# A change to a kernel

A Trainium2 kernel in raw Bass. Each change is traced through the code before it is run; then its result is given, and at the end why.

## The inputs

From the reference program:

~~~python
kernel_name = 'mk_flamingo_gated_d2_seqx_r8_46d71f'
~~~

The reference program's inputs, by name, type and shape:

~~~text
x: float32 [8, 100, 256]
ctx_512: float32 [8, 1444, 64]
g_xattn: float32 [2]
g_ffn: float32 [2]
L0_xattn_Wq: float32 [256, 256]
L0_xattn_Wkv_expand: float32 [512, 64]
L0_xattn_Wout: float32 [256, 256]
L0_ffn_router_w: float32 [8, 256]
L0_ffn_gate_up_proj: float32 [8, 256, 1024]
L0_ffn_down_proj: float32 [8, 512, 256]
L0_ffn_shared_gate_w: float32 [256, 512]
L0_ffn_shared_up_w: float32 [256, 512]
L0_ffn_shared_down_w: float32 [512, 256]
L1_xattn_Wq: float32 [2048, 256]
L1_xattn_w_kc_q: float32 [16, 128, 192]
L1_xattn_w_kc_kv: float32 [16, 128, 64]
L1_xattn_W_qr: float32 [16, 192, 64]
L1_xattn_W_kr: float32 [16, 64, 64]
L1_xattn_Wo: float32 [256, 2048]
L1_ffn_ln1_w: float32 [256]
L1_ffn_ln2_w: float32 [256]
L1_ffn_Wq: float32 [256, 4096]
L1_ffn_Wk: float32 [256, 512]
L1_ffn_Wv: float32 [256, 512]
L1_ffn_Wo: float32 [4096, 256]
L1_ffn_Wr: float32 [256, 32]
L1_ffn_expert_bias: float32 [32]
L1_ffn_Wg: float32 [32, 256, 128]
L1_ffn_Wu: float32 [32, 256, 128]
L1_ffn_Wd: float32 [32, 128, 256]
L1_ffn_Wsg: float32 [256, 128]
L1_ffn_Wsu: float32 [256, 128]
L1_ffn_Wsd: float32 [128, 256]
~~~

## The kernel

This version passes the check below. Parts that the changes do not touch are left out, as marked.

~~~python
import concourse.bass as bass
from concourse import mybir
from contextlib import ExitStack
fp32 = mybir.dt.float32
fp32r = mybir.dt.float32r
bf16 = mybir.dt.bfloat16
u32 = mybir.dt.uint32
ALU = mybir.AluOpType
ACT = mybir.ActivationFunctionType
AX = mybir.AxisListType
def flamingo(nc, a, out, scratch, sorted_x, sorted_y):
    P = 128
    B, S, D = a["ctx_T"].shape[0], a["rope_q"].shape[2], a["xT"].shape[0]
    T = B * S
    NC = D // P
    HALF = T // 2
    HB = B // 2
    SK, DC = a["ctx_T"].shape[2], a["ctx_T"].shape[1] // 2
# ... lines 19 to 27 left out
    H1 = a["L1_xattn_w_kc_qT"].shape[1]
    QB = a["L1_xattn_w_kc_qT"].shape[2]
    QH = QB // 2
# ... lines 31 to 33 left out
    HQ = H1 * S
# ... lines 35 to 46 left out
    with ctx:
# ... lines 48 to 52 left out
        hT = sb("hT", [P, NC, T])
# ... lines 54 to 76 left out
        zerof = sb("zerof", [P, D])
# ... lines 78 to 80 left out
        PS = ctx.enter_context(nc.psum_tensor("PS", [P, 8, 512], fp32))
        st = ExitStack()
        wq0T = sb("wq0T", [P, NC, D], stack=st)
        wo0T = sb("wo0T", [P, NC, D], stack=st)
        wkv0T = sb("wkv0T", [DC, 2 * D], stack=st)
        c0T = sb("c0T", [DC, T], stack=st)
        q0T = sb("q0T", [P, NC, T], stack=st)
        k0T = sb("k0T", [P, NC, T], stack=st)
        v0 = sb("v0", [S, B, D], stack=st)
# ... lines 90 to 92 left out
        att0 = dict(D=sb("d0", [S, 3, HPC, S], stack=st), P=sb("p0", [S, 2, HPC, S], stack=st),
                    T=sb("pt0", [S, 2, HPC, S], stack=st), mx=sb("mx0", [S, 2, HPC], stack=st),
# ... lines 95 to 129 left out
        htok = sb("htok", [S, B, D], stack=st)
        xs = sb("xs", [P, 4, D], stack=st)
# ... lines 132 to 135 left out
        yt = sb("yt", [P, 4, D], stack=st)
        back = sb("back", [S, B, D], stack=st)
# ... lines 138 to 141 left out
        wsd = sb("wsd", [P, SL0, D], stack=st)
        wdn = sb("wdn", [P, E0, SL0, D], stack=st)
# ... lines 144 to 146 left out
        HI = 4
        w2p = sb("w2p", [P, H1 // 2, D], stack=st)
        qs = sb("qs", [P, B, H1, S], fp32r, stack=st)
# ... lines 150 to 153 left out
        kcosN = sb("kcosN", [KP, KT, DC], stack=st)
        ksinN = sb("ksinN", [KP, KT, DC], stack=st)
        kvn = sb("kvn", [KP, 2, KT, DC], stack=st)
        kvs = rstd[0:KP, 0:KT * DC].rearrange("p (t d) -> p t d", d=DC)
        st2 = ExitStack()
        wqhT = sb("wqhT", [P, 2, HI, NC, P], stack=st2)
        kcq = sb("kcq", [P, 2, HI, QB], stack=st2)
        wqrT = sb("wqrT", [DC, 2, HI, 2, QH], stack=st2)
        wkrT = sb("wkrT", [DC, 2, HI, 2, DC], stack=st2)
        wohT = sb("wohT", [P, 2, HI, D], stack=st2)
        kckv = sb("kckv", [P, 2, HI, DC], stack=st2)
        wp = sb("wp", [QH, H1, 2, P], stack=st2)
        ropeq = sb("ropeq", [QH, 4, S], stack=st2)
        qhk = sb("qhk", [P, 2, HALF], stack=st2)
        qlo = sb("qlo", [P, 2, HALF], fp32r, stack=st2)
        rp = sb("rp", [QH, 2, 4, HALF], stack=st2)
        rr = sb("rr", [QH, 2, 2, HALF], stack=st2)
# ... lines 171 to 173 left out
        kl2 = sb("kl2", [DC + 2, 2, SK], fp32r, stack=st3)
        qm2 = sb("qm2", [DC + 2, 2, HQ], fp32r, stack=st3)
        prob = sb("prob", [KP, RING, 2, GC], stack=st3)
        ones = sb("ones", [KP, DC], stack=st3)
        keep = sb("keep", [DC + 2, 1], stack=st3)
# ... lines 179 to 182 left out
        accp = [t.rearrange("p (g n) -> p g n", g=2) for t in (xc[0:KP, 0], hT[0:KP, 1])]
        accd = xc[0:KP, 1].rearrange("p (g n) -> p g n", g=2)
        craw, crec, csum = sq[:, 0, 0:GC], sq[:, 0, GC:2 * GC], sq[:, 1, 0:GC]
        cx = hT[:, 0].rearrange("p (j s) -> p j s", s=S)
# ... lines 187 to 197 left out
        wo2 = sb("wo2", [P, HG, D], stack=st2)
        wqh = sb("wqh", [P, NC, HG * P], fp32r, stack=st2)
        wql = sb("wql", [P, NC, HG * P], fp32r, stack=st2)
        woh = sb("woh", [P, HG, D], fp32r, stack=st2)
        wol = sb("wol", [P, HG, D], fp32r, stack=st2)
# ... lines 203 to 254 left out
        xa = {k: sem(f"xa_{k}") for k in ("rope", "f", "fe", "fd", "qh", "qhe", "qb", "rp", "rr", "qp",
# ... lines 256 to 261 left out
        XQ = 2 * H1
        fs.update(hs=xa["qh"], wqh=xa["qhi"], wql=xa["qlo"], woh=xa["qhe"], wol=xa["qst"], ol=xa["qb"])
# ... lines 264 to 270 left out
        NA = H1 // HI
# ... lines 272 to 288 left out
        def unit_columns(m):
            return slice(m * P, m * P + P) if m < MT - 1 else slice(HQ - P, HQ)
# ... lines 291 to 302 left out
        def half(h):
            return slice(h * HALF, (h + 1) * HALF)
        def toks(b):
            return slice(b * S, (b + 1) * S)
        @block.sync
        def _(sp):
# ... lines 309 to 325 left out
            sp.dma_start(sorted_x.rearrange("(n p) d -> p n d", p=P), zerof[:, None, :].to_broadcast([P, NT, D])).then_inc(ms0["zero"], 16)
# ... lines 327 to 342 left out
                if halves:
                    sp.dma_start(m["wf"][:, slot, 4, :], down[:, 0, :]).then_inc(ld, 16)
                    sp.dma_start(m["wf"][:, slot, 5, :], down[:, 1, :]).then_inc(ld, 16)
                else:
                    sp.dma_start(m["wf"][:, slot, 4:6, :], down).then_inc(ld, 16)
            m1 = moe1
            for w, src in ((wsg, "L0_ffn_shared_gate_w"), (wsu, "L0_ffn_shared_up_w"), (wsd, "L0_ffn_shared_down_w")):
                sp.dma_start(w[:], a[src].rearrange("(c p) n -> p c n", p=P)).then_inc(ms0["wsh"], 16)
            for e in range(E0):
                sp.dma_start(wdn[:, e], dn0[e]).then_inc(ms0["wdn"], 16)
            end_stage(sp, ST_N1)
            def load_tile(i):
                sp.dma_start(xs[:, i % 4, :], sorted_x[i * P:(i + 1) * P, :]).then_inc(ms0["ld"][i % 4], 16)
            def store_tile(i):
                sp.wait_ge(ms0["ye"], i + 1)
                sp.dma_start(sorted_y[i * P:(i + 1) * P, :], yt[:, i % 4, :]).then_inc(ms0["st"][i % 4], 16)
            sp.wait_ge(ms0["sc"], 16 * B)
            for i in range(4):
                load_tile(i)
            for i in range(NT):
                if i + 4 < NT:
                    sp.wait_ge(ms0["xt"], i + 1)
                    load_tile(i + 4)
                store_tile(i)
            end_stage(sp, ST_MOE0)
            for n in range(4):
                sp.dma_start(ropeq[:, n, :], a["rope_q"][n]).then_inc(xa["rope"], 16)
            def load_folds(t):
                hs, j, ld = slice(t * HI, (t + 1) * HI), t % 2, xl["ldf"][t % 2]
                sp.dma_start(wqrT[:, j].rearrange("r h c q -> r h (c q)"), a["L1_xattn_W_qrT"][:, hs, :]).then_inc(ld, 16)
                sp.dma_start(wkrT[:, j].rearrange("r h c q -> r h (c q)"), a["L1_xattn_W_krT"][:, hs, :]).then_inc(ld, 16)
                sp.dma_start(wohT[:, j], a["L1_xattn_WoT"][:, hs, :]).then_inc(ld, 16)
                sp.dma_start(kckv[:, j], a["L1_xattn_w_kc_kvT"][:, hs, :]).then_inc(ld, 16)
            def load_queries(t):
                hs, j, ld = slice(t * HI, (t + 1) * HI), t % 2, xl["ldq"][t % 2]
                sp.dma_start(wqhT[:, j].rearrange("p h c k -> p h (c k)"), a["L1_xattn_WqT"][:, hs, :]).then_inc(ld, 16)
                sp.dma_start(kcq[:, j], a["L1_xattn_w_kc_qT"][:, hs, :]).then_inc(ld, 16)
            for t in range(2):
                load_folds(t)
                load_queries(t)
            end_stage(sp, ST_N2)
            def load_turned(b):
                sp.dma_start(krt[:], a["ctx_T"][b]).then_inc(xb["ldt"], 16)
                sp.dma_start(ksw1[:], a["ctx_Tswap"][b]).then_inc(xb["ldt"], 16)
# ... lines 387 to 400 stand in the diff
            for b in range(-1, B):
                if b + 2 < B:
                    sp.wait_ge(xb["kl"], 3 * (b + 2))
                    load_turned(b + 2)
                if 0 <= b < B - 1:
                    sp.wait_ge(xb["nrot"], 3 * (b + 1))
                    if b > 0:
                        sp.wait_ge(xb["pv"], 4 * b)
                    load_values(b + 1)
                if b + 1 < B:
                    sp.wait_ge(xb["free"], slots_before_rows(b + 1))
                    for r, src in ((DC, nmh), (DC + 1, nml)):
                        row = qm2.bitcast(fp32)[r:r + 1, (b + 1) % 2, :]
                        body, tail = src.bitcast(fp32)[0:MT - 1, :], src.bitcast(fp32)[MT - 1:MT, MT * P - HQ:P]
                        sp.dma_start(row[:, 0:(MT - 1) * P].rearrange("o (m n) -> o m n", n=P), body).then_inc(xb["qm"], 16)
                        sp.dma_start(row[:, (MT - 1) * P:HQ], tail).then_inc(xb["qm"], 16)
            end_stage(sp, ST_XB)
            sp.dma_start(wk2[:], a["L1_ffn_Wk"].rearrange("(c p) n -> p c n", p=P)).then_inc(fs["ldk"], 16)
            sp.dma_start(wv2[:], a["L1_ffn_Wv"].rearrange("(c p) n -> p c n", p=P)).then_inc(fs["ldk"], 16)
            for n in range(2):
                sp.dma_start(rope2[:, n, :], a["rope_f"][n]).then_inc(fs["ldk"], 16)
            wq2_d = a["L1_ffn_Wq"].rearrange("(c p) n -> p c n", p=P)
            wo2_d = a["L1_ffn_Wo"].rearrange("(g h p) n -> g p h n", p=P, h=HG)
            def load_wq2(t):
                sp.dma_start(wq2[:], wq2_d[:, :, t * (HG * P):(t + 1) * (HG * P)]).then_inc(fs["ldq"], 16)
            def load_wo2(t):
                sp.dma_start(wo2[:], wo2_d[t]).then_inc(fs["ldo"], 16)
            load_wq2(0)
            load_wo2(0)
            for t in range(ST_N3, ST_F):
                end_stage(sp, t)
            for t in range(1, G2):
                sp.wait_ge(fs["wql"], XQ + t * HG)
                load_wq2(t)
                sp.wait_ge(fs["wol"], XQ + t * HG)
                load_wo2(t)
            end_stage(sp, ST_F)
            wg1 = a["L1_ffn_Wg"].rearrange("e (c p) n -> e p c n", p=P)
            wu1 = a["L1_ffn_Wu"].rearrange("e (c p) n -> e p c n", p=P)
            wd1 = a["L1_ffn_Wd"].rearrange("e p (m n) -> e p m n", n=P)
            def load_routing(v, j):
                sp.dma_start(m1["wb"][:, j, :], scratch[bass.ds(v + E0, 1), :].to_broadcast([P, T])).then_inc(ms1["ld"][j], 16)
            def load1(it, first):
                for j in range(4):
# ... lines 445 to 461 left out
            for n in range(2 * NC):
                sp.wait_ge(done, n + 1)
                sp.dma_start(out_d[n // 2][:, half(n % 2)], xT[:, n // 2, half(n % 2)]).then_inc(stored, 16)
# ... lines 465 to 467 left out
        def _(pool):
            pool.memset(ident[:], 0.0).then_inc(made, 1)
            pool.memset(mean_w[:], 1.0 / D).then_inc(made, 1)
# ... lines 471 to 501 left out
            def normalise(m, n0, u):
# ... lines 503 to 505 left out
                pool.tensor_tensor(m["P"][:, u % 2], m["D"][:, u % 3],
# ... lines 507 to 552 left out
            def rotate_turned(b, n):
                g, k = n // 3, n % 3
                cols = slice(SEG[g][0], SEG[g][0] + SEG[g][1])
# ... lines 556 to 560 left out
                elif k == 1:
# ... lines 562 to 565 left out
            def rotate_values(b, k):
# ... lines 567 to 571 left out
                elif k == 1:
# ... lines 573 to 576 left out
            for u in range(2 * H1):
# ... lines 578 to 584 left out
                elif u in (25, 27, 29):
# ... lines 586 to 591 left out
            pool.affine_select(out=keep[:], in_=keep[:], compare_op=ALU.is_ge, fill=0.0, base=DC - 1,
# ... lines 593 to 632 left out
            def low_query_weights(m):
                v = slice(m % HG * P, (m % HG + 1) * P)
# ... lines 635 to 666 left out
        def _(act):
# ... lines 668 to 680 left out
            def norm(t, src):
                n = 2 * SQUARES.index(t)
                act.activation(warm[:, n:n + 1] if n < 8 else warm[:, 1:2], epsc[:, 0:1], ACT.Sqrt)
                for h in range(2):
# ... lines 685 to 689 left out
                    act.activation(sq[:, :, half(h)], inp[:, :, half(h)], ACT.Square).then_inc(ns["sq"], 1)
# ... lines 691 to 693 left out
            for c in range(NC):
                for h in range(2):
                    act.wait_ge(p0["q"], c * 2 + h + 1)
                    act.activation(q0T[:, c, half(h)], PS[:, c * 2 + h, 0:HALF], ACT.Copy).then_inc(p0["qe"], 1)
            for b in range(0, B, 2):
                act.wait_ge(p0["v"], b // 2 + 1)
                act.activation(v0[:, b:b + 2, :], PS[0:S, b // 2, :].rearrange("p (b n) -> p b n", b=2),
                               ACT.Copy)
            end_stage(act, ST_PROJ0)
            def exps(m, n0, u, scale):
                act.wait_ge(at["sub"], n0 + u + 1)
                act.activation(m["D"][:, u % 3], m["D"][:, u % 3], ACT.Exp, scale=scale).then_inc(at["exp"], 1)
            def keep_transposed(m, n0, u):
# ... lines 707 to 709 left out
                act.activation(m["T"][:, u % 2].rearrange("p (k h) s -> p k (h s)", k=2), PS[0:S, 4:6, 0:4 * S],
                               ACT.Copy).then_inc(at["pte"], 1)
            def keep0(u):
                act.wait_ge(at["pv"], u + 1)
                act.activation(o0T[:, u % NC, toks(u // NC)], PS[:, 6 + u % 2, 0:S], ACT.Copy).then_inc(at["pve"], 1)
# ... lines 715 to 728 left out
            for b in range(B):
                act.wait_ge(ro0["tt"], b // 2 + 1)
                act.activation(htok[:, b, :], PS[0:S, 4 + b // 2, (b % 2) * D:(b % 2 + 1) * D], ACT.Copy,
# ... lines 732 to 737 left out
            def keep_tokens(i):
# ... lines 739 to 741 left out
                act.activation(xsT[:, i % 2].rearrange("p c n -> p (c n)"), PS[:, 4 * (i % 2) + 3, 0:D], ACT.Copy).then_inc(ms0["xe"], 1)
# ... lines 743 to 746 left out
                act.activation(sgt[:, i % 2], PS[:, 4 * (i % 2), 0:I0], ACT.Silu).then_inc(ms0["sg"], 1)
            def keep_hidden(i):
                act.wait_ge(ms0["at"], i + 1)
                if i >= 2:
                    act.wait_ge(ms0["y"], i - 1)
                act.activation(actT[:, i % 2].rearrange("p j n -> p (j n)"), PS[:, 4 * (i % 2) + 2, 0:I0], ACT.Copy).then_inc(ms0["ae"], 1)
            for k in range(SL0):
                shared_gate(k, (1, 3)[k % 2])
            keep_tokens(0)
            for i in range(NT):
                tile_gate(i)
                if i >= 1:
                    keep_hidden(i - 1)
                if i + 1 < NT:
                    keep_tokens(i + 1)
            shared_gate(SL0, 0)
            keep_hidden(NT - 1)
            for k in range(1, SL0):
                shared_gate(SL0 + k, 4 * (k % 2))
            end_stage(act, ST_MOE0)
            norm("n2", None)
            end_stage(act, ST_N2)
            def high_weights(m, ms, v, slot, turn, first, each):
                act.wait_ge(ms["ld"][slot], turn * each)
                if not first:
                    act.wait_ge(ms["d"], 2 * v - 6)
                act.activation(m["wh"][:, slot], m["wf"][:, slot], ACT.Copy).then_inc(ms["whi"], 1)
            def gate(m, ms, n, k, first):
                act.wait_ge(ms["gu"], n + 1)
                if not first:
                    act.wait_ge(ms["act"], n - 1)
                act.activation(m["sg"][:, k % 2], PS[:, 2 * (k % 2), 0:HALF], ACT.Silu).then_inc(ms["sg"], 1)
            def high_act(m, ms, n, k, first, ready="aw"):
                act.wait_ge(ms[ready], n + 1)
                if not first:
                    act.wait_ge(ms["d"], n - 3)
                act.activation(m["ah"][:, k % 4], m["act"][:, k % 4], ACT.Copy).then_inc(ms["ah"], 1)
            def slices(m, ms, va, count, first, each, turn0, begin=0, final=False):
                for j in range(begin, count):
                    v = va + j
                    for q in range(2):
                        k = 2 * j + q
                        n = 2 * va + k
                        gate(m, ms, n, k, first and k < 2)
                        if not (first and k == 0):
# ... lines 792 to 806 stand in the diff
                    dst = qs[:, (u % 2) * HB:(u % 2) * HB + HB, u // 2, :]
                    act.activation(dst[0:DC], PS[0:DC, 6 + u % 2, 0:HALF].rearrange("p (b s) -> p b s", s=S), ACT.Copy).then_inc(xa["qhi"], 1)
                    if u >= 2:
                        act.wait_ge(xa["qst"], u - 1)
                    act.activation(qlo[DC:P, u % 2], PS[DC:P, 6 + u % 2, 0:HALF], ACT.Copy).then_inc(xa["qlo"], 1)
            end_stage(act, ST_XA)
            def high_keys(b, g):
                cols = slice(SEG[g][0], SEG[g][0] + SEG[g][1])
                act.wait_ge(xb["rot"], 9 * b + 3 * g + 3)
                if b >= 2:
                    act.wait_ge(xb["s"], SP_ * (b - 1))
                act.activation(kth[:, b % 2, cols], krt[:, cols], ACT.Copy).then_inc(xb["kth"], 1)
            def high_queries(b):
                if b >= 2:
                    act.wait_ge(xb["s"], SP_ * (b - 1))
                if b == 0:
                    act.wait_ge(xb["z"], 3)
                act.activation(qm2[:, b % 2], qs[0:DC + 2, b].rearrange("p h s -> p (h s)"), ACT.Copy,
                               scale=keep[:, 0:1]).then_inc(xb["q2"], 1)
            def probabilities(b, s):
                n, k = b * SP_ + s, key_rows(s % KT)
                act.wait_ge(xb["s"], n + 1)
                if n >= RING:
                    m = n - RING
                    i, t = m // KT, m % KT
                    act.wait_ge(xb["pv"], m // 6 + 1)
                    if ADDS[t] is None:
                        act.wait_ge(xb["ad"], 3 * i + (2 if t == KT - 1 else 1))
                    else:
                        act.wait_ge(xb["ap"], 8 * i + ADDS[t])
                act.activation(prob[0:k, n % RING], PS[0:k, 2 * (n % 2):2 * (n % 2) + 2, 0:GC], ACT.Exp).then_inc(xb["ex"], 1)
            def keep_context(i):
                act.wait_ge(xb["pv"], 2 * i + 2)
                if i >= 1:
                    act.wait_ge(xb["cx"], i)
                act.activation(craw, PS[:, 7, 0:GC], ACT.Copy).then_inc(xb["raw"], 1)
            def keep_sums(i, k):
                act.wait_ge(xb["fill"], k + 1)
                if i >= 1:
                    act.wait_ge(xb["inv"], 4 * i)
                act.activation(csum, PS[:, 4 + k % 3, 0:GC], ACT.Copy).then_inc(xb["sums"], 1)
            high_keys(0, 0)
            high_queries(0)
            high_keys(0, 1)
# ... lines 851 to 874 left out
            for n in range(2 * G2):
# ... lines 876 to 878 left out
                for lo, hi in ((slice(0, H), slice(H, P)), (slice(H, P), slice(0, H))):
                    act.activation(ksw[lo, n % 4], PS[hi, n, 0:HALF], ACT.Copy).then_inc(fs["kw"], 1)
            for b in range(B):
                act.wait_ge(fs["v"], b + 1)
                act.activation(v2[:, b, :], PS[0:S, b, :], ACT.Copy).then_inc(fs["ve"], 1)
            def swap_queries(n):
# ... lines 885 to 888 left out
                act.activation(qsw[0:H, n % 2], PS[H:P, bank, 0:HALF], ACT.Copy).then_inc(fs["qw"], 1)
                act.activation(qsw[H:P, n % 2], PS[0:H, bank, 0:HALF], ACT.Copy).then_inc(fs["qw"], 1)
# ... lines 891 to 893 left out
            def keep_turned2(v):
# ... lines 895 to 897 left out
                act.activation(pt2[:, v % 2], PS[0:S, 2, 0:4 * S], ACT.Copy).then_inc(at["pte"], 1)
            def keep_values2(v):
# ... lines 900 to 906 left out
                act.activation(o2h[:, y % 3, :, b % HB, :], PS[:, 3, 0:4 * S].rearrange("p (h s) -> p h s", s=S),
                               ACT.Copy).then_inc(at["pve"], 1)
            def high_query_weights(m):
                g, n = m // HG, m % HG
                v = slice(n * P, (n + 1) * P)
# ... lines 912 to 914 left out
                act.activation(wqh[:, :, v], wq2[:, :, v], ACT.Copy).then_inc(fs["wqh"], 1)
            def high_output_weights(m):
# ... lines 917 to 920 left out
                act.activation(woh[:, h], wo2[:, h], ACT.Copy).then_inc(fs["woh"], 1)
# ... lines 922 to 941 left out
            act.activation(moe1["hh"][:], h1[:], ACT.Copy).then_inc(ms1["hh"], 1)
            act.wait_ge(ms1["ld"][0], 48)
            act.activation(moe1["wh"][:, 0], moe1["wf"][:, 0], ACT.Copy).then_inc(ms1["whi"], 1)
            act.wait_ge(ro2["lg"], 1)
            act.activation(sc2[:], PS[0:S, 0, 0:B * E1].rearrange("p (b e) -> p b e", e=E1), ACT.Sigmoid).then_inc(ro2["sig"], 1)
            for h in range(2):
                act.wait_ge(ro2["t"], h + 1)
                act.activation(rT2[:, half(h)], PS[0:E1, 2 + h, 0:HALF], ACT.Copy).then_inc(ro2["te"], 1)
# ... lines 950 to 961 left out
        def _(dve):
            def centre(t, src):
                for h in range(2):
                    dve.wait_ge(ns["mean"], 2 * ROOTS.index(t) + h + 1)
                    dve.tensor_tensor(xc[:, :, half(h)], src[:, :, half(h)],
# ... lines 967 to 972 left out
            def scale(t, src, dst, w=None):
                r, bank = 2 * ROOTS.index(t), 6 if t == "r0" else 4
                for h in range(2):
                    dve.wait_ge(ns["bc"], r + h + 1)
                    if w is None:
                        last = dve.tensor_tensor(dst[:, :, half(h)], src[:, :, half(h)],
# ... lines 979 to 981 left out
                    else:
                        if t == "r0":
                            dve.wait_ge(ns["ms"], 3 + h)
                        for c in range(NC):
                            dve.scalar_tensor_tensor(dst[:, c, half(h)], src[:, c, half(h)], ln_w[:, w, c:c + 1],
# ... lines 987 to 993 left out
            norm("n0", xT, hT)
            end_stage(dve, ST_N0)
            for c in range(NC):
                for h in range(2):
                    dve.wait_ge(p0["k"], c * 2 + h + 1)
                    dve.tensor_copy(k0T[:, c, half(h)], PS[:, 4 + c * 2 + h, 0:HALF])
            end_stage(dve, ST_PROJ0)
            def shift(m, n0, u):
# ... lines 1002 to 1007 left out
                dve.tensor_tensor(m["D"][:, u % 3].rearrange("p (k h) s -> p k h s", k=2), banks,
                                  m["mx"][:, u % 2].rearrange("p (k h) -> p k h", k=2)[:, :, :, None].to_broadcast([S, 2, 4, S]),
                                  ALU.subtract).then_inc(at["sub"], 1)
            def inverse_sum(m, n0, u):
                dve.wait_ge(at["exp"], n0 + u + 1)
                dve.tensor_reduce(m["mx"][:, u % 2], m["D"][:, u % 3], AX.X, ALU.add).then_inc(at["sum"], 1)
# ... lines 1014 to 1023 left out
            def residual(done, base, gcol):
                for c in range(NC):
                    for h in range(2):
                        if done is not None:
                            dve.wait_ge(done, c * 2 + h + 1)
                        dve.scalar_tensor_tensor(xT[:, c, half(h)], PS[:, base + 2 * c + h, 0:HALF], gates[:, gcol:gcol + 1],
                                                 xT[:, c, half(h)], ALU.mult, ALU.add)
# ... lines 1031 to 1033 left out
            norm("n1", xT, hT)
# ... lines 1035 to 1085 left out
            def keep_output(i):
# ... lines 1087 to 1089 left out
                dve.tensor_copy(yt[:, i % 4, :], PS[:, 4 * (i % 2) + 3, D:2 * D]).then_inc(ms0["ye"], 1)
            def moe_residual(h, bank, ready, count):
                dve.wait_ge(ready, count)
                for c in range(NC):
                    dve.scalar_tensor_tensor(xT[:, c, half(h)], PS[:, bank + c, 0:HALF], gates[:, 2:3], xT[:, c, half(h)],
                                             ALU.mult, ALU.add).then_inc(ms0["res"], 1)
            for k in range(SL0):
                shared_product(k, (2, 7)[k % 2])
            moe_residual(0, 4, ms0["sd"], SL0)
            for i in range(NT):
                tile_product(i)
                if i >= 2:
                    keep_output(i - 2)
            shared_product(SL0, 1)
            keep_output(NT - 2)
            shared_product(SL0 + 1, 5)
            keep_output(NT - 1)
            for k in range(2, SL0):
                shared_product(SL0 + k, 4 * (k % 2) + 1)
            moe_residual(0, 6, ms0["cb"], 1)
            moe_residual(1, 2, ms0["cb"], 2)
            end_stage(dve, ST_MOE0)
            norm("n2", xT, hT)
            end_stage(dve, ST_N2)
            def product(m, ms, n, k, first, slot=None, q=None):
                dve.wait_ge(ms["sg"], n + 1)
                if not first:
                    dve.wait_ge(ms["d"], n - 3)
                if slot is None:
                    dve.tensor_tensor(m["act"][:, k % 4], m["sg"][:, k % 2], PS[:, 2 * (k % 2) + 1, 0:HALF], ALU.mult).then_inc(ms["act"], 1)
                else:
                    dve.tensor_tensor(m["aw"][:, k % 2], m["sg"][:, k % 2], PS[:, 2 * (k % 2) + 1, 0:HALF], ALU.mult).then_inc(ms["act"], 1)
                    dve.wait_ge(ms["act"], n + 1)
                    dve.tensor_tensor(m["act"][:, k % 4], m["aw"][:, k % 2], m["wb"][:, slot, half(q)], ALU.mult).then_inc(ms["aw"], 1)
            def low_act(m, ms, n, k):
                dve.wait_ge(ms["ah"], n + 1)
                dve.tensor_tensor(m["al"][:, k % 4], m["act"][:, k % 4], m["ah"][:, k % 4].bitcast(fp32),
                                  ALU.subtract).then_inc(ms["al"], 1)
            def slices(m, ms, va, count, first, weighted, begin=0):
                for j in range(begin, count):
                    for q in range(2):
                        k = 2 * j + q
                        n = 2 * va + k
                        product(m, ms, n, k, first and k < 4, j % 4 if weighted else None, q)
# ... lines 1134 to 1145 stand in the diff
                        dve.wait_ge(xa["rr"], 2 * u - 2)
                    bl = 2 + 2 * (u % 2)
                    lo = PS[0:QH, bl, 0:HALF].rearrange("p (b s) -> p b s", s=S)
                    hi = PS[0:QH, bl + 1, 0:HALF].rearrange("p (b s) -> p b s", s=S)
                    o = [rp[:, u % 2, n].rearrange("p (b s) -> p b s", s=S) for n in range(4)]
                    dve.tensor_tensor(o[0], lo, cosl, ALU.mult).then_inc(xa["rp"], 1)
                    dve.tensor_tensor(o[1], hi, sinl, ALU.mult).then_inc(xa["rp"], 1)
                    dve.tensor_tensor(o[2], hi, cosh, ALU.mult).then_inc(xa["rp"], 1)
                    dve.tensor_tensor(o[3], lo, sinh, ALU.mult).then_inc(xa["rp"], 1)
                w = u - 2
                if w >= 0:
                    dve.wait_ge(xa["qlo"], w + 1)
                    dst = qs[:, (w % 2) * HB:(w % 2) * HB + HB, w // 2, :]
                    dve.tensor_tensor(dst[DC:P], PS[DC:P, 6 + w % 2, 0:HALF].rearrange("p (b s) -> p b s", s=S),
                                      qlo[DC:P, w % 2].bitcast(fp32).rearrange("p (b s) -> p b s", s=S),
                                      ALU.subtract).then_inc(xa["qst"], 1)
            end_stage(dve, ST_XA)
            slot, freed = iter(range(1 << 20)), iter(range(1, 1 << 20))
            def low_keys(b, g):
                cols = slice(SEG[g][0], SEG[g][0] + SEG[g][1])
                dve.wait_ge(xb["kth"], 3 * b + g + 1)
                dve.tensor_tensor(kl2[0:DC, b % 2, cols], krt[0:DC, cols], kth[0:DC, b % 2, cols].bitcast(fp32),
                                  ALU.subtract).then_inc(xb["kl"], 1)
            def maximum(u):
                k, g, m = next(slot), u // MT, u % MT
                dve.wait_ge(xb["fill"], k + 1)
                dve.tensor_reduce(mx3[:, m, g:g + 1], PS[:, 4 + k % 3, 0:SEG[g][1]], AX.X, ALU.max).then_inc(xb["free"], 1)
                return next(freed)
            def negative_maxima(b, k):
                dve.wait_ge(xb["free"], k)
                dve.tensor_reduce(nmx[:], mx3[:], AX.X, ALU.max, negate=True).then_inc(xb["nmx"], 1)
            def maxima_rows(b):
                k = next(slot)
                dve.wait_ge(xb["fill"], k + 1)
                if b >= 1:
                    dve.wait_ge(xb["qm"], 64 * b)
                dve.tensor_copy(nmh[:], PS[0:MT, 4 + k % 3, 0:P]).then_inc(xb["nmh"], 1)
                dve.wait_ge(xb["nmh"], b + 1)
                dve.tensor_tensor(nml[:], PS[0:MT, 4 + k % 3, 0:P], nmh[:].bitcast(fp32), ALU.subtract).then_inc(xb["free"], 1)
                next(freed)
            def add_probabilities(i, s):
                if s == 8:
                    n = i * KT + 7
                    dve.wait_ge(xb["ex"], n + 1)
                    dve.tensor_tensor(accd, prob[:, (n - 4) % RING], prob[:, n % RING], ALU.add).then_inc(xb["ad"], 1)
                elif s == 0:
# ... lines 1192 to 1215 left out
            dve.memset(kl2[DC:DC + 2].bitcast(fp32), 1.0).then_inc(xb["one"], 1)
# ... lines 1217 to 1266 left out
            def split_inputs(h):
                dve.tensor_copy(h1h[:, :, half(h)], h1[:, :, half(h)]).then_inc(fs["hs"], 1)
                dve.wait_ge(fs["hs"], XQ + 2 * h + 1)
                dve.tensor_tensor(h1l[:, :, half(h)], h1[:, :, half(h)], h1h[:, :, half(h)].bitcast(fp32),
                                  ALU.subtract).then_inc(fs["hs"], 1)
            split_inputs(0)
            for n in range(2 * G2):
                k_ = kr[:, n // 2, half(n % 2)].rearrange("p (b s) -> p b s", s=S)
# ... lines 1275 to 1303 left out
            def add_outputs(x, c):
                dve.wait_ge(fs["o"], 3 * x + c + 2)
                r = R[:, c, half(x % 2)]
# ... lines 1307 to 1360 left out
            for c in range(NC):
                for h in range(2):
                    n = 2 * c + h
                    dve.scalar_tensor_tensor(xT[:, c, half(h)], PS[:, 4 + n, 0:HALF], gates[:, 3:4], xT[:, c, half(h)],
# ... lines 1365 to 1367 left out
        def _(pe):
# ... lines 1369 to 1380 left out
            def norm(t, src):
                n = 2 * SQUARES.index(t)
                if src is not None:
                    for h in range(2):
                        for c in range(NC):
                            last = mm(PS[:, h, 0:HALF], mean_w[:], src[:, c, half(h)], start=(c == 0), stop=(c == NC - 1))
# ... lines 1387 to 1398 left out
            for c in range(NC):
                for h in range(2):
                    for i in range(NC):
                        last = mm(PS[:, c * 2 + h, 0:HALF], wq0T[:, i, c * P:(c + 1) * P], hT[:, i, half(h)],
                                  start=(i == 0), stop=(i == NC - 1))
                    last.then_inc(p0["q"], 1)
            for c in range(NC):
                for h in range(2):
                    mm(PS[:, 4 + c * 2 + h, 0:HALF], wkv0T[:, c * P:(c + 1) * P], c0T[:, half(h)],
                       start=True, stop=True).then_inc(p0["k"], 1)
            for b in range(0, B, 2):
                pe.wait_ge(p0["qe"], b // 2 + 1)
                for i in range(2):
                    last = mm(PS[0:S, b // 2, i * D:(i + 1) * D], c0T[:, toks(b + i)], wkv0T[:, D:2 * D], start=True, stop=True)
# ... lines 1413 to 1449 left out
            for c in range(NC):
                for h in range(2):
                    for i in range(NC):
                        last = mm(PS[:, c * 2 + h, 0:HALF], wo0T[:, i, c * P:(c + 1) * P], o0T[:, i, half(h)],
# ... lines 1454 to 1468 left out
            for b in range(B):
                for c in range(NC):
                    last = mm(PS[0:S, 0, b * E0:(b + 1) * E0], hT[:, c, toks(b)], rwT[:, c, :], start=(c == 0), stop=(c == NC - 1))
            last.then_inc(ro0["lg"], 1)
            for b in range(B):
                for c in range(NC):
                    last = pe.transpose(PS[0:S, 4 + b // 2, (b % 2) * D + c * P:(b % 2) * D + (c + 1) * P], hT[:, c, toks(b)], ident[:])
# ... lines 1476 to 1487 left out
            def shared_hidden(n, h, bg, bu):
                k = n % SL0
                for w, bank in ((wsg, bg), (wsu, bu)):
                    for c in range(NC):
                        last = mm(PS[:, bank, 0:HALF], w[:, c, k * P:(k + 1) * P], hT[:, c, half(h)], start=(c == 0), stop=(c == NC - 1))
# ... lines 1493 to 1522 left out
            def tile_down(i, e):
# ... lines 1524 to 1526 left out
                for j in range(SL0):
                    rhs = wdn[:, bass.ds(e, 1), j, :].rearrange("p o n -> p (o n)")
                    last = mm(PS[:, 4 * (i % 2) + 3, D:2 * D], actT[:, i % 2, j, :], rhs, start=(j == 0), stop=(j == SL0 - 1))
# ... lines 1530 to 1569 left out
            tile_down(NT - 1, tile_expert[NT - 1])
            pe.wait_ge(ms0["ae"], NT)
            pe.wait_ge(ms0["ye"], NT - 1)
            for k in range(SL0):
                shared_down(SL0 + k, 2, stop=False)
                if k + 2 < SL0:
                    shared_hidden(SL0 + k + 2, 1, *((0, 1), (4, 5))[k % 2])
            pe.wait_ge(ms0["ye"], NT)
            combine(0, 6, True)
            combine(1, 2, False)
            end_stage(pe, ST_MOE0)
            norm("n2", xT)
            end_stage(pe, ST_N2)
            def split3(out_, wh, wl, mh, ml, start, stop):
                mm(out_, wh, mh, start=start, stop=False)
                mm(out_, wh, ml, start=False, stop=False)
                return mm(out_, wl, mh, start=False, stop=stop)
            def hidden(m, ms, n, k, j, v, q, first):
                if q == 0:
                    pe.wait_ge(ms["wlo"], v + 1)
                if not first:
                    pe.wait_ge(ms["act"], n - 1)
                for t in range(2):
                    for c in range(NC):
                        last = split3(PS[:, 2 * (k % 2) + t, 0:HALF], m["wh"][:, j % 4, 2 * t + c], m["wl"][:, j % 4, 2 * t + c],
                                      m["hh"][:, c, half(q)], m["hl"][:, c, half(q)], c == 0, c == NC - 1)
                last.then_inc(ms["gu"], 1)
            def down(m, ms, n, k, j, q, stop=False):
                pe.wait_ge(ms["al"], n + 1)
                for c in range(NC):
                    last = split3(PS[:, 4 + 2 * c + q, 0:HALF], m["wh"][:, j % 4, 4 + c], m["wl"][:, j % 4, 4 + c],
                                  m["ah"][:, k % 4], m["al"][:, k % 4], False, stop)
                last.then_inc(ms["d"], 1)
            def slices(m, ms, va, count, first, final=False):
                for j in range(count):
                    for q in range(2):
                        k = 2 * j + q
                        n = 2 * va + k
                        hidden(m, ms, n, k, j, va + j, q, first and k < 2)
                        if not (first and k < 2):
                            down(m, ms, n - 2, k - 2, (j - 1) % 4, q)
                if final:
                    for q in range(2):
                        down(m, ms, 2 * (va + count - 1) + q, 2 * (count - 1) + q, count - 1, q, stop=True)
# ... lines 1614 to 1650 stand in the diff
                                  start=True, stop=True)
                    last.then_inc(xa["qb"], 1)
# ... lines 1653 to 1664 stand in the diff
                k = len(held)
                if k >= 3:
                    pe.wait_ge(*held[k - 3])
                held.append(emptied_by)
                return 4 + k % 3
            freed = iter(range(1, 1 << 20))
            def queries_keys(b, u):
                g, m = u // MT, u % MT
                cols, keys = unit_columns(m), slice(SEG[g][0], SEG[g][0] + SEG[g][1])
                if m == 0:
                    pe.wait_ge(xb["kth"], 3 * b + g + 1)
                    pe.wait_ge(xb["kl"], 3 * b + g + 1)
                if u == 0:
                    pe.wait_ge(xb["one"], 1)
                    pe.wait_ge(xb["q2"], b + 1)
                bank = PS[:, next_slot((xb["free"], next(freed))), 0:SEG[g][1]]
                mm(bank, qs[:, b].rearrange("p h s -> p (h s)")[:, cols], kth[:, b % 2, keys], start=True, stop=False)
                mm(bank, qm2[:, b % 2, cols], kl2[:, b % 2, keys], start=False, stop=True).then_inc(xb["fill"], 1)
            def maxima_turned(b):
                k = next_slot((xb["free"], next(freed)))
                pe.wait_ge(xb["nmx"], b + 1)
                pe.transpose(PS[0:MT, k, 0:P], nmx[:], ident[:]).then_inc(xb["fill"], 1)
            def scores(b, s):
                n, hp, t = b * SP_ + s, s // KT, s % KT
                keys = slice(t * KP, t * KP + key_rows(t))
                if s == 0:
                    pe.wait_ge(xb["qm"], 64 * (b + 1))
                if n >= 2:
                    pe.wait_ge(xb["ex"], n - 1)
                for g in range(2):
                    mm(PS[0:key_rows(t), 2 * (n % 2) + g, 0:GC], kth[:, b % 2, keys],
                       qs[:, b, 8 * hp + 4 * g:8 * hp + 4 * g + 4].rearrange("p h s -> p (h s)"), start=True, stop=False)
                for g in range(2):
                    last = mm(PS[0:key_rows(t), 2 * (n % 2) + g, 0:GC], kl2[:, b % 2, keys],
                              qm2[:, b % 2, (2 * hp + g) * GC:(2 * hp + g + 1) * GC], start=False, stop=True)
                last.then_inc(xb["s"], 1)
            def values(c):
                b, i = c // 4, c // 2
                if c % 4 == 0:
                    pe.wait_ge(xb["nrot"], 3 * (b + 1))
                if c % 2 == 0 and i >= 1:
                    pe.wait_ge(xb["raw"], i)
                pe.wait_ge(xb["ex"], 6 * c + 6)
                for n in range(6 * c, 6 * c + 6):
                    t = n % KT
                    for g in range(2):
                        last = mm(PS[g * DC:g * DC + DC, 7, 0:GC], kvn[0:key_rows(t), b % 2, t], prob[0:key_rows(t), n % RING, g],
                                  start=(t == 0), stop=(t == KT - 1))
                last.then_inc(xb["pv"], 1)
            def probability_sums(i):
                k = next_slot((xb["sums"], i + 1))
                pe.wait_ge(xb["ad"], 3 * i + 3)
                for g in range(2):
                    last = mm(PS[g * DC:g * DC + DC, k, 0:GC], ones[:], accd[:, g], start=True, stop=True)
                last.then_inc(xb["fill"], 1)
            def project(b):
                k = next_slot((xb["free"], next(freed)))
                pe.wait_ge(xb["cx"], 2 * b + 2)
                for c in range(NC):
                    for p in range(H1 // 2):
                        last = mm(PS[:, k, c * S:(c + 1) * S], w2p[:, p, c * P:(c + 1) * P], cx[:, p], start=(p == 0), stop=(p == H1 // 2 - 1))
# ... lines 1726 to 1752 left out
            for n in range(2 * G2):
                g, q = n // 2, n % 2
                for c in range(NC):
                    last = mm(PS[:, n, 0:HALF], wk2[:, c, g * P:(g + 1) * P], h1[:, c, half(q)], start=(c == 0), stop=(c == NC - 1))
# ... lines 1757 to 1762 left out
            def queries2(n):
# ... lines 1764 to 1773 left out
                v = slice(m * P, (m + 1) * P)
                for c in range(NC):
                    mm(PS[:, query_bank(n), 0:HALF], wqh[:, c, v], h1h[:, c, half(h)], start=(c == 0), stop=False)
                    mm(PS[:, query_bank(n), 0:HALF], wqh[:, c, v], h1l[:, c, half(h)], start=False, stop=False)
                    last_ = mm(PS[:, query_bank(n), 0:HALF], wql[:, c, v], h1h[:, c, half(h)], start=False, stop=(c == NC - 1))
# ... lines 1779 to 1808 left out
            def outputs2(x, j):
# ... lines 1810 to 1819 left out
                for i in range(2):
                    h = 4 * k + j % 2 * 2 + i
                    y, v = (2 * x + k) % 3, slice(c * P, (c + 1) * P)
# ... lines 1823 to 1854 left out
def kernel(**inputs):
# ... lines 1856 to 1862 left out
    B, S, D = inputs["x"].shape
    SK, DC = inputs["ctx_512"].shape[1:]
    KT = 12
    KP = -(-SK // KT)
    QB = inputs["L1_xattn_w_kc_q"].shape[2]
    H1, P = inputs["L1_xattn_w_kc_q"].shape[0:2]
    arg = {k: np.asarray(v) for k, v in inputs.items()}
    ctx = arg.pop("ctx_512")
    def swap(t):
        return np.concatenate([t[..., DC // 2:], t[..., :DC // 2]], axis=-1)
    def turned(t):
        return np.concatenate([np.swapaxes(t, -1, -2)] * 2, axis=-2)
    def tiled(t):
        pad = np.zeros(t.shape[:-2] + (KT * KP - SK, DC), np.float32)
        t = np.concatenate([t, pad], axis=-2)
        return np.swapaxes(t.reshape(t.shape[:-2] + (KT, KP, DC)), -3, -2)
    laid = {
        "ctx_T": turned(ctx), "ctx_Tswap": turned(swap(ctx)), "ctx_N": tiled(ctx), "ctx_Nswap": tiled(swap(ctx)),
        "xT": arg.pop("x").reshape(B * S, D).T,
        "ctx0T": ctx[:, :S].reshape(B * S, DC).T,
# ... lines 1883 to 1886 left out
        "L1_xattn_WqT": arg.pop("L1_xattn_Wq").reshape(H1, P, D // P, P).transpose(3, 0, 2, 1).reshape(P, H1, D),
# ... lines 1888 to 1891 left out
        "L1_xattn_WoT": arg.pop("L1_xattn_Wo").T.reshape(H1, P, D).transpose(1, 0, 2),
# ... lines 1893 to 1895 left out
    sk_, ck_ = (np.repeat(t, 2, axis=-1) for t in rope(SK, DC))
    sk_ = sk_ * np.where(np.arange(DC) < DC // 2, -1, 1).astype(np.float32)
# ... lines 1898 to 1908 left out
    out = nc.dram_tensor("out_0", (D, B * S), fp32, kind="ExternalOutput").ap()
    scratch = nc.dram_tensor("routing", (64, B * S), fp32, kind="Internal").ap()
    rows = (B * S // P + inputs["L0_ffn_gate_up_proj"].shape[0]) * P
    sorted_x, sorted_y = (nc.dram_tensor(n, (rows, D), fp32, kind="Internal").ap() for n in ("sorted_x", "sorted_y"))
    flamingo(nc, aps, out, scratch, sorted_x, sorted_y)
    r = run_bass_kernel_spmd(nc, [arrays], core_ids=[0])
    return r.results[0]["out_0"].T.reshape(B, S, D)
~~~

## The check

Each version is built for the chip and then run in the instruction-level simulator with its race detector on. The run must end, and the outputs must be finite and agree with the reference within bounds. A version can fail by a data race, a semaphore race, a deadlock, NaN or inf, wrong values, a read of memory that it has not written, or a refusal by the build. The simulator fills memory that was never written with NaN and refuses most reads of bytes that still belong to an earlier tile.

## Change 1, to the kernel above

~~~diff
--- before.py
+++ after.py
@@ -387,14 +387,13 @@
             def load_values(b):
                 sp.dma_start(kvn[:, b % 2], a["ctx_N"][b]).then_inc(xb["ldn"], 16)
                 sp.dma_start(kvs, a["ctx_Nswap"][b]).then_inc(xb["ldn"], 16)
-            for t in range(2, NA):
-                sp.wait_ge(xa["f"], (t - 1) * HI)
-                load_folds(t)
             for tab, src in ((kcosT, "rope_kcosT"), (ksinT, "rope_ksinT"), (kcosN, "rope_kcosN"), (ksinN, "rope_ksinN")):
                 sp.dma_start(tab[:], a[src]).then_inc(xb["tab"], 16)
             load_turned(0)
             load_values(0)
             for t in range(2, NA):
+                sp.wait_ge(xa["f"], (t - 1) * HI)
+                load_folds(t)
                 sp.wait_ge(xa["qb"], (t - 1) * (2 * HI))
                 load_queries(t)
             end_stage(sp, ST_XA)
@@ -792,15 +791,18 @@
                             high_act(m, ms, n - 1, (k - 1) % 8, first and k < 5)
                         if q == 0 and not (final and j == count - 1):
                             high_weights(m, ms, v + 1, (j + 1) % 4, turn0 + (j + 1) // 4 + 1, first and j < 3, each)
-            for h in range(H1):
+            def keep_fold(h):
                 act.wait_ge(xa["f"], h + 1)
-                act.activation(wp[:, h].rearrange("p c n -> p (c n)"), PS[0:QH, 4 + 2 * (h % 2), 0:2 * P], ACT.Copy).then_inc(xa["fe"], 1)
+                act.activation(wp[:, h].rearrange("p c n -> p (c n)"), PS[0:QH, 1, 0:2 * P], ACT.Copy).then_inc(xa["fe"], 1)
+            keep_fold(0)
             for s in range(2 * H1 + 3):
+                if s % 2 == 1 and s // 2 + 1 < H1:
+                    keep_fold(s // 2 + 1)
                 if s < 2 * H1:
                     act.wait_ge(xa["qh"], s + 1)
                     if s >= 2:
                         act.wait_ge(xa["qb"], s - 1)
-                    act.activation(qhk[:, s % 2], PS[:, s % 2, 0:HALF], ACT.Copy).then_inc(xa["qhe"], 1)
+                    act.activation(qhk[:, s % 2], PS[:, 0, 0:HALF], ACT.Copy).then_inc(xa["qhe"], 1)
                 u = s - 3
                 if u >= 0:
                     act.wait_ge(xa["qp"], u + 1)
@@ -1134,12 +1136,15 @@
                         if not (first and k == 0):
                             low_act(m, ms, n - 1, (k - 1) % 8)
             cosl, sinl, cosh, sinh = (ropeq[:, n, None, :].to_broadcast([QH, HB, S]) for n in range(4))
-            for h in range(H1):
+            def keep_output_fold(h):
                 half_ = slice(DC * (h % 8 // 4), DC * (h % 8 // 4) + DC)
                 dve.wait_ge(xa["f"], h + 1)
-                dve.tensor_copy(w2p[half_, 4 * (h // 8) + h % 4, :], PS[half_, 5 + 2 * (h % 2), 0:D]).then_inc(xa["fd"], 1)
+                dve.tensor_copy(w2p[half_, 4 * (h // 8) + h % 4, :], PS[half_, 1, 2 * P:2 * P + D]).then_inc(xa["fd"], 1)
+            keep_output_fold(0)
             dve.wait_ge(xa["rope"], 64)
             for u in range(2 * H1 + 2):
+                if u % 2 == 0 and u // 2 + 1 < H1:
+                    keep_output_fold(u // 2 + 1)
                 if u < 2 * H1:
                     dve.wait_ge(xa["qb"], u + 1)
                     if u >= 2:
@@ -1614,37 +1619,34 @@
             def open_sums():
                 for b in range(4, 8):
                     mm(PS[:, b, 0:HALF], zerob[:, 0:P], zerob[:], start=True, stop=False)
-            for h in range(H1):
+            def fold(h):
                 t, j, i = h // HI, (h // HI) % 2, h % HI
-                bq = 2 * (h % 2)
                 if i == 0:
                     pe.wait_ge(xl["ldf"][j], 64 * (t // 2 + 1))
-                if h >= 2:
-                    pe.wait_ge(xa["fe"], h - 1)
-                    pe.wait_ge(xa["fd"], h - 1)
+                if h >= 1:
+                    pe.wait_ge(xa["fe"], h)
+                    pe.wait_ge(xa["fd"], h)
                 for c in range(2):
-                    mm(PS[0:QH, 4 + bq, c * P:(c + 1) * P], wqrT[:, j, i, c, :], wkrT[:, j, i].rearrange("p a d -> p (a d)"),
+                    mm(PS[0:QH, 1, c * P:(c + 1) * P], wqrT[:, j, i, c, :], wkrT[:, j, i].rearrange("p a d -> p (a d)"),
                        start=True, stop=True)
                 half_ = slice(DC * (h % 8 // 4), DC * (h % 8 // 4) + DC)
-                mm(PS[half_, 5 + bq, 0:D], kckv[:, j, i], wohT[:, j, i], start=True, stop=True).then_inc(xa["f"], 1)
+                mm(PS[half_, 1, 2 * P:2 * P + D], kckv[:, j, i], wohT[:, j, i], start=True, stop=True).then_inc(xa["f"], 1)
+            fold(0)
             for s in range(2 * H1 + 2):
                 if s < 2 * H1:
                     h, q = s // 2, s % 2
                     if s % (2 * HI) == 0:
                         pe.wait_ge(xl["ldq"][(h // HI) % 2], 32 * (h // (2 * HI) + 1))
-                    if s >= 2:
-                        pe.wait_ge(xa["qhe"], s - 1)
+                    if s >= 1:
+                        pe.wait_ge(xa["qhe"], s)
                     for c in range(NC):
-                        last = mm(PS[:, s % 2, 0:HALF], wqhT[:, (h // HI) % 2, h % HI, c, :], hT[:, c, half(q)], start=(c == 0), stop=(c == NC - 1))
+                        last = mm(PS[:, 0, 0:HALF], wqhT[:, (h // HI) % 2, h % HI, c, :], hT[:, c, half(q)], start=(c == 0), stop=(c == NC - 1))
                     last.then_inc(xa["qh"], 1)
                 u = s - 1
                 if 0 <= u < 2 * H1:
                     pe.wait_ge(xa["qhe"], u + 1)
                     if u >= 2:
                         pe.wait_ge(xa["rp"], 4 * u - 4)
-                    elif u == 0:
-                        pe.wait_ge(xa["fe"], H1)
-                        pe.wait_ge(xa["fd"], H1)
                     h = u // 2
                     for c in range(2):
                         last = mm(PS[0:QH, 2 + 2 * (u % 2) + c, 0:HALF], kcq[:, (h // HI) % 2, h % HI, c * QH:(c + 1) * QH], qhk[:, u % 2],
@@ -1653,12 +1655,16 @@
                 u = s - 2
                 if u >= 0:
                     pe.wait_ge(xa["rr"], 2 * u + 2)
+                    if u % 2 == 0:
+                        pe.wait_ge(xa["fe"], u // 2 + 1)
                     if u >= 2:
                         pe.wait_ge(xa["qst"], u - 1)
                         pe.wait_ge(xa["qhi"], u - 1)
                     for c in range(2):
                         last = mm(PS[:, 6 + u % 2, 0:HALF], wp[:, u // 2, c, :], rr[:, u % 2, c], start=(c == 0), stop=(c == 1))
                     last.then_inc(xa["qp"], 1)
+                if s % 2 == 0 and s // 2 + 1 < H1:
+                    fold(s // 2 + 1)
             end_stage(pe, ST_XA)
             held = []
             def next_slot(emptied_by):
~~~

### Trace

1. The hunks, in diff order.
 - SP: `load_folds(t)` moves behind the table loads, `load_turned(0)` and `load_values(0)`, and alternates with `load_queries(t)`. Semaphores: `xa["f"]`, `xa["qb"]`, `ldf`, `ldq`, `tab`, `ldt`, `ldn`.
 - ACT: the loop copying fold results to `wp` becomes `keep_fold(h)`, called before the loop and at odd `s`. Its source moves from bank 4 or 6 to bank 1, columns 0:2P. The `qhk` copy reads bank 0 only.
 - DVE: the `w2p` copy becomes `keep_output_fold(h)`, called before the loop and at even `u`. Its source moves from bank 5 or 7 to bank 1, columns 2P:2P+D.
 - PE: `fold(h)` writes bank 1 and waits for `fe`, `fd` >= h. Queries go to bank 0 and wait for `qhe` >= s. The H1 waits at u == 0 go.
 - PE: `wp` use gains `fe` >= u//2+1, and `fold(s//2+1)` ends each even `s`.

2. SP order. Could a fold slot be overwritten early? At t=2 the wait is `f` >= 4, so folds 0..3, the readers of slot 0, have completed. At t=3 it is `f` >= 8, which covers folds 4..7 in slot 1. Tables and `krt`, `kvn`, `kvs` load earlier but still after `end_stage(sp, ST_N2)`. `kvs` is a view of `rstd`, which no other printed line uses. Where `krt` lives is left out; no printed line ties it to a fold operand.

3. Does SP starve PE? Fold 8 sits at the end of s=14 and needs `ldf[0]` >= 128. `load_folds(2)` needs `f` >= 4, and fold 3 is issued at the end of s=4. `load_queries(2)` needs `qb` >= 8, reached at s=8, and is needed at s=16. `load_folds(3)` then needs `f` >= 8 (fold 7, end of s=12) and is needed by fold 12 at s=22. In general the folds of t wait behind `qb` >= 8(t-2), PE step 8(t-2), well before step 8t-2. This closes.

4. Deadlock at the first trips.
 - PE: fold 0, query 0, then fold 1, which waits `fe` >= 1 and `fd` >= 1. ACT runs `keep_fold(0)` and DVE `keep_output_fold(0)` before their loops, on `f` >= 1.
 - PE s=1: `qhe` >= 1 comes from ACT s=0, which needs only `qh` >= 1.
 - ACT s=1: `keep_fold(1)` needs `f` >= 2, given at the end of PE s=0. DVE u=0 wants the same value, then `qb` >= 1 from PE s=1.
 - PE s=2: `qhe` >= 2 from ACT s=1; product 0 needs `rr` >= 2, fed by DVE u=0, and `fe` >= 1. Fold 2 needs `fe`, `fd` >= 2, both already made.

5. Middle and last trips. At PE s=2m the waits include `qhe` >= 2m (ACT s=2m-1), `rp` >= 8m-8 (DVE u=2m-3), `rr` >= 4m-2 (DVE u=2m-2 through Pool), `qst` and `qhi` >= 2m-3 (DVE u=2m-2, ACT s=2m-1). Fold m+1 needs `fe` >= m+1 from ACT s=2m-1 and `fd` >= m+1 from DVE u=2m-2. All precede the takers of `f` >= m+2, namely ACT s=2m+1 and DVE u=2m. The last fold, H1-1, is issued at s=2H1-4; `s // 2 + 1 < H1` and `u // 2 + 1 < H1` cover each h once. No cycle.

6. Single bank 0. Query s overwrites bank 0 after `qhe` >= s, so ACT's read of query s-1 is complete. The `qhk` slot s%2 is reused after `qb` >= s-1, as before. Closed.

7. Removed H1 waits. They kept `qb` products in banks 4 and 5 away from undrained folds. Folds now use only bank 1, so bank sets 2..5 and 6..7 no longer meet them. `wp[:, u // 2]` is protected by `fe` >= u//2+1 at even u, and the odd u follows on the same queue.

8. Shapes and written bits in bank 1. `PS[0:S, b // 2, :].rearrange(..., b=2)` against D columns each gives 2D = 512, so D=256, and P=128. Then 2P:2P+D is 256:512; the bank is exactly full with 512 fp32. The three matmuls have start and stop both true; a later start clears bits, not data, and nothing accumulates. Closed.

9. PE against readers of bank 1. `fold(h)` waits `fe` >= h and `fd` >= h, so both copies of fold h-1 have completed before the write. The readers wait `f` >= h+1, carried by the third matmul, and matmuls complete in order. Closed.

10. Are the two readers of bank 1 ordered against each other? ACT: `act.wait_ge(xa["f"], h + 1)` then a read of `PS[0:QH, 1, 0:2 * P]`. DVE: `dve.wait_ge(xa["f"], h + 1)` then a read of `PS[half_, 1, 2 * P:2 * P + D]`. For h=0 both are at the head of their loops with that same single wait; neither waits for `fe` or `fd`. One increment releases both. `half_` is 0:DC for h=0..3, and `0:QH` starts at partition 0, so quadrant 0 is shared. The old code read bank 4+2(h%2) on ACT and bank 5+2(h%2) on DVE, always different banks.

11. Do disjoint columns excuse it? The Trainium skill's PSUM page says that two engines on one bank and quadrant at once collide, ScalarE read with VectorE read included, even at disjoint columns, and that readers mostly get wrong data. Each copy here is 256 elements wide, so the reads overlap in time when released together. By contrast, printed gate code keeps ACT on bank 2(k%2) and DVE on the next one.

12. Later folds repeat it: for h=1, ACT s=1 and DVE u=0 wait only on `f` >= 2 and their own unrelated earlier work; nothing orders the two copies.

13. Weighing: loads, counts, slot reuse and operand shapes hold. The fault met first is the unordered pair of ACT and DVE reads of bank 1 after fold 0, released by one increment, so present on every schedule as an unordered pair. The remaining doubt is whether the detector counts two reads of disjoint columns. The forecast is a PSUM bank conflict.

Verdict before the run: it fails with a data race (chance of passing: 34 in 100).

### Result

The version failed with a data race.

~~~text
PsumBankConflict: PSUM bank conflict (core 0): Activation READ(PS) and the earlier DVE READ(PS) both use PSUM bank 1, partitions 0-31, and nothing orders them: the earlier instruction is DVE instruction #164 and engine Activation is only synchronized with DVE instructions through #163.
Prior Instruction I-4894 : DVE TensorCopy wait:S[xa_f]>=1 out=[dt.float32@w2p_set:[[2048, 64], [1, 256]]] in=[dt.float32@PS_set+768:[[4096, 64], [1, 256]]]  update:S[xa_fd]++1
Current Instruction I-2189 : ACT Activation wait:S[xa_f]>=1 out=[dt.float32@wp_set:[[4096, 96], [1, 256]]] in=[dt.float32@PS_set+512:[[4096, 96], [1, 256]], 0, 1, 0] func=ActivationFunctionType.Copy  update:S[xa_fe]++1
~~~

## Trying a fix

Step 10 found it: ACT I-2189 reads bank 1 at PS_set+512 and DVE I-4894 at +768, 256 columns each, both released by xa_f >= 1. One read must wait for the other; DVE waiting for `fe` suits, since it trails ACT without a cycle.

~~~diff
--- before.py
+++ after.py
@@ -1140,4 +1140,5 @@
                 half_ = slice(DC * (h % 8 // 4), DC * (h % 8 // 4) + DC)
                 dve.wait_ge(xa["f"], h + 1)
+                dve.wait_ge(xa["fe"], h + 1)
                 dve.tensor_copy(w2p[half_, 4 * (h // 8) + h % 4, :], PS[half_, 1, 2 * P:2 * P + D]).then_inc(xa["fd"], 1)
             keep_output_fold(0)
~~~

`fe` >= h+1 orders the DVE read after the ACT read of each fold, and PE's `fd` wait orders the next ACT read after DVE. DVE u=2m now needs ACT to enter s=2m+1; ACT s=2m needs DVE only through u=2m-3, and fold m+1 only through u=2m-2, so no cycle appears. Left-out Pool lines and the earlier table and context loads remain the doubt, a modest one. Chance of passing: 82 in 100.

The patched version passed the check.

The run confirms that `dve.wait_ge(xa["fe"], h + 1)` orders the two drains and that the loop ends; nothing was run on a chip. The patch cures the fault with one wait per fold, keeps the whole change, and gives up the overlap of the two drains. The older `xa["f"]` wait before it is now redundant but harmless. Making `keep_fold` wait for `fd` would be another place to mend.

## Why change 1 failed

The rule is in the message and in the Trainium skill's PSUM page: two engines must not access one bank and 32-partition quadrant at once, reads against reads included. In the old code ACT drained bank 4 or 6 and DVE bank 5 or 7.

A chip could meet the fault too, wherever the two reads overlap in time: by that page such a collision ends with status 1004 and readers mostly get wrong data.

The trace in hindsight. Step 10 decided the case and step 11 supplied the rule for disjoint columns; both hold. The recounts hold as well: `fold(8)` at s=14 with `ldf` 128, `rr` >= 4m-2, the last fold at s=2H1-4, and D=256, which the 256-element rows of the message confirm.

The result settles the doubt in step 13: the checker does count two reads of disjoint columns. For h with h % 8 of 4 or more, `half_` moves to 64:128 and still meets the 96 partitions of `0:QH` in partitions 64-95, so step 12 is right that later folds repeat the fault.

Step 2 left the place of `krt` open, and the path to `rr` through Pool in steps 4 and 5 lies in left-out lines. The patched version keeps that load order and those waits, and it passed.

To carry over. When a change packs results that two engines drain into one PSUM bank, check that something orders the two drains wherever they share a 32-partition quadrant, even if both only read and their columns are disjoint.
